# A change to a kernel

A Trainium2 kernel in raw Bass. Each change is traced through the code before it is run; then its result is given, and at the end why.

## The inputs

From the reference program:

~~~python
kernel_name = 'mk_gnn_resnorm_d2_gnn_r8_28f723'
~~~

The reference program's inputs, by name, type and shape:

~~~text
x: float32 [6250, 128]
src: int32 [100000]
dst: int32 [100000]
edge_weight: float32 [100000]
L0_gnn_W1: float32 [128, 128]
L0_gnn_b1: float32 [128]
L0_gnn_W2: float32 [256, 128]
L0_gnn_b2: float32 [128]
L0_gnn_W3: float32 [128, 128]
L0_gnn_b3: float32 [128]
L1_gnn_W: float32 [128, 128]
L1_gnn_b: float32 [128]
~~~

## The kernel

This version passes the check below. Parts that the changes do not touch are left out, as marked.

~~~python
import concourse.bass as bass
from concourse import mybir
from contextlib import ExitStack
P = 128
D = 128
N = 6250
E = 100000
H = -(-N // P)
NP = P * H
HX = -(-H // 4) * 4
GT = 4
GE = GT * P
TA = 2 * GT
PA = 98
T = PA * TA
EP = T * P
G = T // GT
UN = 4
IT = G // UN
RING = 2 * UN
ITR = G // RING
EPA = TA * P
LASTN = N - (H - 1) * P
LASTE = E - (PA - 1) * EPA
CH = 7
CN = CH * P
XL = 16
CROWS = NP + P
NACC = GT
NB = -(-H // GT)
CB = CROWS // P
NBB = -(-CB // GT)
ZR = 4 * P
SPLIT = 4
EPS = 1e-5
AHEAD = RING - 1
WEIGHTS, CONSTS = 6, 12
assert SPLIT * CH % GT == 0 and H == CH * CH and G % UN == 0 and ZR % P == 0 and 0 < LASTE <= EPA and 0 < LASTN <= P
ALU = mybir.AluOpType
ACT = mybir.ActivationFunctionType
AX_X = mybir.AxisListType.X
F32 = mybir.dt.float32
I32 = mybir.dt.int32
U8 = mybir.dt.uint8
U16 = mybir.dt.uint16
def gnn_kernel(nc, x, src, dst, edge_weight, W1, b1, W2, b2, W3, b3, WL, bL, out):
    ds = bass.ds
    IOA = bass.IndirectOffsetOnAxis
    with ExitStack() as ctx:
        def sb(name, shape, dt=F32):
            return ctx.enter_context(nc.sbuf_tensor(name, shape, dt))
        def psum(name, shape):
            return ctx.enter_context(nc.psum_tensor(name, shape, F32))
        def sem(name):
            return ctx.enter_context(nc.semaphore(name))
        def dram(name, shape, dt=F32):
            return nc.dram_tensor(name, shape, dt, kind="Internal").ap()
        q_tab = dram("q_tab", [NP, D])
        c_tab = dram("c_tab", [CROWS, D])
        seg_tab = dram("seg_tab", [EP, D])
        acc_tab = [dram(f"acc_tab{k}", [CROWS, D]) for k in range(NACC)]
        dst_tab = dram("dst_tab", [T, P])
        base_tab = dram("base_tab", [1, T], I32)
        seg_row_tab = dram("seg_row_tab", [G, 2, GE], U8)
        src_row_tab = dram("src_row_tab", [G, GE], U16)
        ident = sb("ident", [P, P])
        before = sb("before", [P, P])
        after = sb("after", [P, P])
# ... lines 69 to 88 left out
        bl_bc = sb("bl_bc", [P, D])
        whole = sb("whole", [P, 3 * HX * D + 8 * EPA])
        x_sb, p_sb, q_sb = (whole[:, k * HX * D:(k + 1) * HX * D].rearrange("p (h d) -> p h d", d=D) for k in range(3))
        edge_part = [whole[0:PA, 3 * HX * D + k * EPA:3 * HX * D + (k + 1) * EPA] for k in range(8)]
        dst_i, src_i = (a.bitcast(I32) for a in edge_part[0:2])
        dst_f, cid, src_f, cont, w_a, rel = edge_part[2:]
        qg = whole[:, 3 * HX * D:3 * HX * D + RING * GE].rearrange("p (r t d) -> p r t d", t=GT, d=D)
        acc_sb = [whole[:, c * NACC * CH * D:(c + 1) * NACC * CH * D].rearrange("p (h d) -> p h d", d=D) for c in range(CH)]
        prev_i = sb("prev_i", [PA, 1], I32)
        prev_f = sb("prev_f", [PA, 1])
        cid_off = sb("cid_off", [PA, 1])
        base_f = sb("base_f", [PA, TA])
        base_i = sb("base_i", [PA, TA], I32)
        opens = rel
        rel_u8 = sb("rel_u8", [PA, EPA], U8)
        cont_u8 = sb("cont_u8", [PA, EPA], U8)
        src_u16 = sb("src_u16", [PA, EPA], U16)
        base_row = sb("base_row", [1, T], I32)
        lasts = sb("lasts", [PA, TA + 1])
        prev_c = sb("prev_c", [PA, CH])
        last_c = sb("last_c", [PA, CH])
        src_t = sb("src_t", [P, T])
        src_ti = sb("src_ti", [P, T + AHEAD * GT], I32)
        rel_t = sb("rel_t", [P, T])
        w_t = sb("w_t", [P, T])
        to_trash = sb("to_trash", [P, T])
        rows = q_sb
        x1 = p_sb
        compact_T = [q_sb, x_sb]
        compact = p_sb
        res = q_sb
        tile_of = sb("tile_of", [P, H])
        tile_i = sb("tile_i", [P, H], I32)
        tile_less = sb("tile_less", [P, 2, CH, TA])
        tile_in = sb("tile_in", [P, H])
        below = sb("below", [P, H])
        start = sb("start", [P, H + 1])
        full = sb("full", [P, H])
        in_col = sb("in_col", [P, H])
        col_full = sb("col_full", [P, H])
        col_off = sb("col_off", [P, H])
        col_off_i = sb("col_off_i", [P, HX], I32)
        end_i = sb("end_i", [P, H], I32)
        tmp_h = sb("tmp_h", [P, H])
        part = sb("part", [P, CH, 6])
        mv = sb("mv", [P, H, 2])
        std = sb("std", [P, H])
        rstd = sb("rstd", [P, H])
        shift_by = sb("shift_by", [P, H])
        eps = sb("eps", [P, 1])
        src_idx = sb("src_idx", [P, RING, GT], I32)
        row_bc = sb("row_bc", [P, UN, 2 * GE], U8)
        win = sb("win", [P, UN, GT, D])
        spare_rows = sb("spare_rows", [P, CH, D])
        oh = sb("oh", [P, 2, GE])
        junk = sb("junk", [P, GT, P])
        dup = sb("dup", [P, GT])
        move = sb("move", [P, GT])
        m1 = sb("m1", [P, 2, GE])
        m2 = sb("m2", [P, 2, GE])
        run = sb("run", [P, 2, GE])
        run_e = sb("run_e", [P, UN, GT, D])
        sel = m2
        msg = run_e
        halves = lambda a: a[:, :, :, :].rearrange("p (s a) b d -> p s (a b d)", s=2)
        above = halves(run_e)
        node_oh = halves(win)
        xT = oh
        cols_of = lambda a: [a[:, k * D:(k + 1) * D] for k in range(a.shape[1] // D)]
        hot = [c for a in (win[:, :, :, :].rearrange("p a t d -> p (a t d)"), oh[:, :, :].rearrange("p a e -> p (a e)"),
                           run[:, :, :].rearrange("p a e -> p (a e)"), junk[:, :, :].rearrange("p t d -> p (t d)"),
                           run_e[:, :, :, :].rearrange("p a t d -> p (a t d)")) for c in cols_of(a)]
        hot_late = len(hot) - UN * GT
        m1_ps = psum("m1_ps", [P, 2, GE])
        z_ps = psum("z_ps", [P, 2, GE])
        t_ps = psum("t_ps", [P, 2, GE])
        s_ps = psum("s_ps", [P, 2, GE])
        by_col = lambda a: a[:, :, :].rearrange("p a (b d) -> p (a b) d", d=D)
        by_block = lambda a: a.rearrange("p (b d) -> p b d", d=D)
        place_ps = [m1_ps[:, 0, :], m1_ps[:, 1, :], z_ps[:, 0, :], z_ps[:, 1, :]]
        pq_banks = [t_ps, z_ps]
        tile_ps = [t_ps, t_ps, s_ps]
# ... lines 171 to 182 left out
        opens_done, cid_sum = sem("opens_done"), sem("cid_sum")
        tabs_ready, dst_st, tabs_st = sem("tabs_ready"), sem("dst_st"), sem("tabs_st")
        base_ld = sem("base_ld")
        src_ready, tr_out, tr_copied = sem("src_ready"), sem("tr_out"), sem("tr_copied")
# ... lines 187 to 189 left out
        node_oh_done, lasts_ps, tile_found = sem("node_oh_done"), sem("lasts_ps"), sem("tile_found")
        tile_rows = [sem(f"tile_rows{k}") for k in range(len(edge_rows))]
        start_done, start_next = sem("start_done"), sem("start_next")
        full_done, full_sum = sem("full_done"), sem("full_sum")
        places_done, hot_done, mid_ps, mid_sb, placed_ps, placed = map(
            sem, ("places_done", "hot_done", "mid_ps", "mid_sb", "placed_ps", "placed"))
        blocks_ps, blocks_act, blocks_dve, c_first, c_st = map(sem, ("blocks_ps", "blocks_act", "blocks_dve", "c_first", "c_st"))
        idx_done = sem("idx_done")
# ... lines 198 to 214 left out
        def grp(i, r, n=UN):
            return n * i + r
        def i_of(i, r, n=UN):
            return n // UN * i + r // UN
        def runs(i, r, n=UN):
            return not isinstance(i, int) or 0 <= n * i + r < G
        def old(i, r, n=UN):
            return not isinstance(i, int) or n * i + r >= 0
        def batch(b):
            return range(b * GT, min(H, (b + 1) * GT))
        def block_batch(k):
            return slice(k * GT, min(CB, (k + 1) * GT))
        def blocks_read(eng, stage, k):
            if k % 2 == 0:
                eng.wait_ge(blocks_act, stage * -(-NBB // 2) + k // 2 + 1)
            else:
                eng.wait_ge(blocks_dve, stage * (NBB // 2) + k // 2 + 1)
        node = lambda a: a.rearrange("(h p) d -> p h d", p=P)
        block = ctx.enter_context(nc.Block())
        @block.gpsimd
        def _(pool):
# ... lines 236 to 246 left out
            nc.gpsimd.iota(iota_f[:], pattern=[[1, P]], base=0, channel_multiplier=0, **kw).then_inc(consts, 1)
            nc.gpsimd.iota(trash[:], pattern=[[0, 1]], base=NP, channel_multiplier=1, **kw).then_inc(consts, 1)
            pool.wait_ge(consts_a, 5)
            nc.gpsimd.affine_select(out=ident[:], in_=ident[:], compare_op=ALU.not_equal, fill=1.0, base=0,
# ... lines 251 to 259 left out
            pool.wait_ge(wt_ld, 16 * WEIGHTS)
            nc.gpsimd.tensor_tensor(wpq[:, 0, :], w2[:, 0, :], w2[:, 1, :], ALU.subtract).then_inc(wpq_done, 1)
            nc.gpsimd.tensor_copy(wpq[:, 1, :], w2[:, 1, :]).then_inc(wpq_done, 1)
            nc.gpsimd.memset(zeros[:], 0.0).then_inc(zeros_set, 1)
            pool.wait_ge(dst_st, 16)
            for c in range(CH):
                k = c % len(edge_rows)
                pool.wait_ge(tile_found, c + 1)
                if c >= len(edge_rows):
                    pool.wait_ge(counted, c - len(edge_rows) + 1)
                for h in range(CH):
                    pool.indirect_dma_start(edge_rows[k][:, h, :], None, dst_tab[:, :],
                                            IOA(ap=tile_i[:, c * CH + h:c * CH + h + 1], axis=0)).then_inc(tile_rows[k], 16)
            pool.wait_ge(q_st, 16 * (HX // GT))
            def gather(i, r):
                pool.wait_ge(idx_done, grp(i, r, RING) + 1)
                if old(i, r - RING, RING):
                    pool.wait_ge(m1_done, grp(i, r - RING, RING) + 1)
                pool.sem_inc(pool_waited, 1)
                for j in range(GT):
                    pool.indirect_dma_start(qg[:, r, j, :], None, q_tab[:, :],
                                            IOA(ap=src_idx[:, r, j:j + 1], axis=0)).then_inc(q_ld[r], 16)
# ... lines 282 to 288 left out
            for s in range(UN):
                pool.wait_ge(run_st[s], 16 * IT)
            for h in range(H):
                pool.indirect_dma_start(rows[:, h, :], None, seg_tab[:, :],
                                        IOA(ap=end_i[:, h:h + 1], axis=0)).then_inc(seg_ld[h // CH], 16)
            pool.wait_ge(late_ld, 32)
            for c in range(CH):
                cols = slice(c * CH, (c + 1) * CH)
                pool.wait_ge(x1_done, c + 1)
                nc.gpsimd.tensor_tensor(res[:, cols, :], x1[:, cols, :], bl_bc[:, :].unsqueeze(1).to_broadcast([P, CH, D]), ALU.add).then_inc(res_done, 1)
            pool.wait_ge(acc_zero, 16 * (1 + (NACC - 1) * -(-CROWS // ZR)))
            pool.wait_ge(res_st, 16 * CH)
            def scatter(i, r):
                pool.wait_ge(idx_done, G + AHEAD + grp(i, r) + 1)
                pool.wait_ge(msg_ev, grp(i, r) + 1)
                for j in range(GT):
                    if old(i, r - 1):
                        pool.wait_ge(acc_add[j], 16 * grp(i, r))
                    pool.sem_inc(pool_waited, 1)
                    pool.indirect_dma_start(acc_tab[j][:, :], IOA(ap=src_idx[:, r, j:j + 1], axis=0), msg[:, r, j, :], None,
                                            compute_op=ALU.add).then_inc(acc_add[j], 16)
            for r in range(UN):
                scatter(0, r)
            with pool.Fori(1, IT) as i:
                for r in range(UN):
                    scatter(i, r)
            for c in range(CH):
                pool.wait_ge(acc_ld[c], 16 * NACC)
                a = acc_sb[c]
                nc.gpsimd.tensor_tensor(a[:, 0:CH, :], a[:, 0:CH, :], a[:, CH:2 * CH, :], ALU.add).then_inc(half_sum, 1)
        @block.sync
        def _(sp):
            ev = lambda a: a[0:(PA - 1) * EPA].rearrange("(p j) -> p j", j=EPA)
            tail = lambda a: a[(PA - 1) * EPA:E].rearrange("(a j) -> a j", a=1)
            cut = 96
            sp.dma_start(dst_i[0:cut, :], ev(dst)[0:cut, :]).then_inc(dst_ld, 16)
            sp.wait_ge(pads_set, 2)
            sp.dma_start(prev_i[1:PA, :], ev(dst)[:, EPA - 1:EPA], allow_slow_non_contiguous=True).then_inc(dst_ld, 16)
            sp.dma_start(dst_i[cut:PA - 1, :], ev(dst)[cut:PA - 1, :]).then_inc(dst_ld, 16)
            sp.dma_start(dst_i[PA - 1:PA, 0:LASTE], tail(dst)).then_inc(dst_ld, 16)
            sp.wait_ge(pads_set, 4)
            for a, sbuf, s in ((src, src_i, src_ld), (edge_weight, w_a, w_ld)):
                sp.dma_start(sbuf[0:cut, :], ev(a)[0:cut, :]).then_inc(s, 16)
                sp.dma_start(sbuf[cut:PA - 1, :], ev(a)[cut:PA - 1, :]).then_inc(s, 16)
                sp.dma_start(sbuf[PA - 1:PA, 0:LASTE], tail(a)).then_inc(s, 16)
            sp.wait_ge(tabs_ready, 1)
            sp.dma_start(dst_tab.rearrange("(p k) e -> p (k e)", p=PA), dst_f[:, :]).then_inc(dst_st, 16)
            sp.wait_ge(tabs_ready, 2)
            sp.dma_start(base_tab.rearrange("a (p k) -> p (a k)", p=PA), base_i[:, :], allow_slow_non_contiguous=True).then_inc(base_ld, 16)
            for a, sbuf in ((seg_row_tab[:, 0, :], rel_u8), (seg_row_tab[:, 1, :], cont_u8), (src_row_tab, src_u16)):
                sp.dma_start(a.rearrange("(p q) e -> p q e", p=PA), sbuf[:, :].rearrange("p (q e) -> p q e", e=GE)).then_inc(tabs_st, 16)
            sp.wait_ge(base_ld, 16)
            sp.dma_start(base_row[:, :], base_tab[:, :]).then_inc(base_ld, 16)
            for k in range(HX // GT):
                sp.wait_ge(pq_sb, 2 * k + 2)
                b = min(H, (k + 1) * GT)
                sp.dma_start(node(q_tab[k * GT * P:b * P, :]), q_sb[:, k * GT:b, :]).then_inc(q_st, 16)
            sp.wait_ge(tabs_st, 48)
            sp.wait_ge(base_ld, 32)
            def bases(i):
                return nc.values_load_multi_w_load_instructions(
                    base_row[0:1, ds(UN * GT * i, UN * GT)], engines=bass.OrderedEngineSet([mybir.EngineType.SP]), min_val=0, max_val=NP,
                    skip_runtime_bounds_check_because="a count of segments opened before a tile is below the count of nodes")[1]
            def windows(r, base, sems):
                for j in range(GT):
                    sp.dma_start(win[:, r, j, :], c_tab[ds(base[r * GT + j], P), :]).then_inc(sems[r], 16)
            def store_compact(stage, sems):
                first = bases(0)
                for k in range(NBB):
                    if k == UN:
                        sp.wait_ge(c_first, 16 * (stage + 1))
                        windows(0, first, sems)
                    b = block_batch(k)
                    blocks_read(sp, stage, k)
                    sp.dma_start(node(c_tab[b.start * P:b.stop * P, :]), compact[:, b, :]).then_inc(c_st if k else c_first, 16)
                sp.wait_ge(c_st, 16 * (NBB - 1) * (stage + 1))
                for r in range(1, UN):
                    windows(r, first, sems)
            def rows0(i, r):
                sp.dma_start(row_bc[:, r, :], seg_row_tab.rearrange("g a e -> g (a e)")[ds(grp(i, r), 1), :].to_broadcast([P, 2 * GE])).then_inc(row_ld[r], 16)
            def rows1(i, r):
                sp.dma_start(row_bc[:, r, :].bitcast(U16), src_row_tab[ds(grp(i, r), 1), :].to_broadcast([P, GE])).then_inc(row2_ld[r], 16)
            sp.wait_ge(counted, CH)
            for r in range(UN):
                rows0(0, r)
            store_compact(0, win_ld)
            def load0(i, r, base):
                sp.wait_ge(run_done, grp(i, r - UN) + 1)
                sp.sem_inc(sp_waited, 1)
                rows0(i, r)
                sp.wait_ge(m1_done, grp(i, r - UN) + 1)
                windows(r, base, win_ld)
            with sp.Fori(1, IT) as i:
                base = bases(i)
                for r in range(UN):
                    load0(i, r, base)
            spans = [(acc_tab[0], NP, P)] + [(acc_tab[k], a, min(ZR, CROWS - a)) for k in range(1, NACC) for a in range(0, CROWS, ZR)]
            sp.wait_ge(zeros_set, 1)
            for c in range(CH):
# ... lines 388 to 390 left out
            for c in range(CH):
                sp.wait_ge(res_done, c + 1)
                sp.dma_start(node(acc_tab[0][0:NP, :])[:, c * CH:(c + 1) * CH, :], res[:, c * CH:(c + 1) * CH, :]).then_inc(res_st, 16)
            sp.wait_ge(run_done, G)
            for r in range(UN):
                rows1(0, r)
            store_compact(1, win2_ld)
            def load1(i, r, base):
                sp.wait_ge(dup_done, grp(i, r - UN) + 1)
                sp.sem_inc(sp_waited, 1)
                rows1(i, r)
                sp.wait_ge(msg_done, grp(i, r - UN) + 1)
                windows(r, base, win2_ld)
# ... lines 404 to 409 left out
            for c in range(CH):
                for k in range(NACC):
                    sp.dma_start(acc_sb[c][:, k * CH:(k + 1) * CH, :], node(acc_tab[k][0:NP, :])[:, c * CH:(c + 1) * CH, :]).then_inc(acc_ld[c], 16)
            for c in range(CH):
                sp.wait_ge(out_done, c + 1)
                w = CH - (c == CH - 1)
                sp.dma_start(node(out[c * CN:c * CN + w * P, :]), acc_sb[c][:, 0:w, :]).then_inc(out_st, 16)
            sp.dma_start(out[(H - 1) * P:N, :], acc_sb[CH - 1][0:LASTN, CH - 1, :]).then_inc(out_st, 16)
            sp.wait_ge(out_st, 16 * (CH + 1))
        @block.scalar
        def _(act):
            for sbuf, a in ((w1[:], W1), (w2[:], W2.rearrange("(k p) d -> p k d", p=P)), (wl[:], WL),
                            (bias[:, 0:1], b1.rearrange("(p a) -> p a", a=1)), (bias[:, 1:2], b2.rearrange("(p a) -> p a", a=1)),
                            (bias[:, 2:3], b3.rearrange("(p a) -> p a", a=1))):
                act.dma_start(sbuf, a).then_inc(wt_ld, 16)
            for k in range(len(x_ld) - 1):
                act.dma_start(x_sb[:, k * XL:(k + 1) * XL, :], node(x[k * XL * P:(k + 1) * XL * P, :])).then_inc(x_ld[k], 16)
            act.wait_ge(pads_set, 5)
            act.dma_start(x_sb[0:LASTN, H - 1, :], x[(H - 1) * P:N, :]).then_inc(x_ld[-1], 16)
            act.dma_start(w3[:], W3).then_inc(late_ld, 16)
            act.dma_start(bl_bc[:], bL.rearrange("(a d) -> a d", a=1).to_broadcast([P, D])).then_inc(late_ld, 16)
            act.wait_ge(wT_ps, 2)
            nc.scalar.activation(wT[:, :, :], z_ps[:, 0, 0:2 * D].rearrange("p (k d) -> p k d", d=D), ACT.Copy).then_inc(wT_sb, 1)
            act.wait_ge(wf_ps, 1)
            nc.scalar.activation(wf[:, :, :], z_ps[:, 1, 0:2 * D].rearrange("p (k d) -> p k d", d=D), ACT.Copy).then_inc(wf_sb, 1)
            nc.scalar.activation(bias12[:], z_ps[:, 1, 2 * D:2 * D + 1], ACT.Identity, bias=bias[:, 1:2]).then_inc(wf_sb, 1)
            def xT_copy(k):
                act.wait_ge(xT_ps, k + 1)
                if k >= 2:
                    act.wait_ge(pq_ps, 2 * (k - 1))
                nc.scalar.activation(xT[:, k % 2, :], m1_ps[:, k % 2, :], ACT.Copy).then_inc(xT_sb, 1)
            def pq_copy(k):
                for a, to in enumerate((p_sb, q_sb)):
                    act.wait_ge(pq_ps, 2 * k + a + 1)
                    nc.scalar.activation(to[:, k * GT:(k + 1) * GT, :], by_block(pq_banks[k % 2][:, a, :]), ACT.Copy).then_inc(pq_sb, 1)
            for k in range(HX // GT + 1):
                if k < HX // GT:
                    xT_copy(k)
                if k >= 1:
                    pq_copy(k - 1)
            def place(stage, b):
                banks = place_ps if stage == 0 else place_ps[2:]
                to = compact_T[stage][:, :, :].rearrange("p h d -> p (h d)")
                _, offs = nc.values_load_multi_w_load_instructions(
                    col_off_i[0:1, b * GT:(b + 1) * GT], engines=bass.OrderedEngineSet([mybir.EngineType.Activation]), min_val=0, max_val=NP,
                    skip_runtime_bounds_check_because="a count of full nodes in the columns before is below the count of nodes")
                act.wait_ge(placed_ps, stage * NB + b + 1)
                for j, h in enumerate(batch(b)):
                    if stage * H + h > 0:
                        act.wait_ge(placed, stage * H + h)
                    nc.scalar.activation(to[:, ds(offs[j], P)], banks[b % len(banks)][:, j * P:(j + 1) * P], ACT.Copy).then_inc(placed, 1)
            def copy_blocks(stage):
                if stage == 1:
                    act.wait_ge(res_done, CH)
                for k in range(0, NBB, 2):
                    b = block_batch(k)
                    act.wait_ge(blocks_ps, stage * NBB + k + 1)
                    nc.scalar.activation(compact[:, b, :], block_ps[k % 4][:, 0:b.stop - b.start, :], ACT.Copy).then_inc(blocks_act, 1)
            act.wait_ge(q_st, 16 * (HX // GT))
            for b in range(NB):
                act.wait_ge(places_done, 1 + (batch(b)[0] >= SPLIT * CH))
                place(0, b)
            copy_blocks(0)
            def relu_1(i, r):
                s = r % 2
                act.wait_ge(m1_done, grp(i, r) + 1)
                if old(i, r - 2):
                    act.wait_ge(z_done, grp(i, r - 2) + 1)
                nc.scalar.activation(m1[:, s, :], m1_ps[:, s, :], ACT.Relu, bias=bias12[:]).then_inc(relu1, 1)
            def relu_2(i, r):
                s = r % 2
                act.wait_ge(z_done, grp(i, r) + 1)
                if old(i, r - 2):
                    act.wait_ge(run_done, grp(i, r - 2) + 1)
                nc.scalar.activation(m2[:, s, :], z_ps[:, s, :], ACT.Relu, bias=bias[:, 2:3]).then_inc(relu2, 1)
            def store(i, r):
                act.wait_ge(t_done, grp(i, r) + 1)
                if old(i, r - UN):
                    act.wait_ge(run_st[r % UN], 16 * i_of(i, r))
                nc.scalar.activation(run_e[:, r % UN, :, :], t_ps[:, r % 2, :].rearrange("p (t d) -> p t d", d=D), ACT.Copy).then_inc(run_ev, 1)
                act.wait_ge(run_ev, grp(i, r) + 1)
                act.dma_start(seg_tab.rearrange("(g t e) d -> g e t d", e=P, t=GT)[ds(grp(i, r), 1)].rearrange("a e t d -> (a e) t d"),
                              run_e[:, r % UN, :, :]).then_inc(run_st[r % UN], 16)
            def step0(i, r):
                for part, lag in ((relu_1, 0), (relu_2, 1), (store, 3)):
                    if runs(i, r - lag):
                        part(i, r - lag)
            for r in range(UN):
                step0(0, r)
            with act.Fori(1, IT) as i:
                for r in range(UN):
# ... lines 501 to 503 left out
            def roots(n, c):
                act.wait_ge(var_done, n * CH + c + 1)
                cols = slice(c * CH, (c + 1) * CH)
                nc.scalar.activation(std[:, cols], mv[:, cols, 1], ACT.Sqrt, bias=eps[:]).then_inc(std_done, 1)
            def middle(b):
                act.wait_ge(mid_ps, b + 1)
                if b >= 2:
                    act.wait_ge(placed_ps, NB + b - 1)
                w = len(batch(b)) * P
                nc.scalar.activation(m1[:, b % 2, 0:w], m1_ps[:, b % 2, 0:w], ACT.Copy).then_inc(mid_sb, 1)
            roots(0, 0)
            for c in range(CH):
# ... lines 516 to 524 left out
            def mix_ev(i, r):
                s = r % 2
                act.wait_ge(mt_done, grp(i, r) + 1)
                if old(i, r - 2):
                    act.wait_ge(msg_done, grp(i, r - 2) + 1)
                nc.scalar.activation(m1[:, s, :], m1_ps[:, s, :], ACT.Copy).then_inc(mt_ev, 1)
            def message_ev(i, r):
                s = r % 2
                act.wait_ge(msg_done, grp(i, r) + 1)
                if old(i, r - UN):
                    for k in range(NACC):
                        act.wait_ge(acc_add[k], 16 * (grp(i, r - UN) + 1))
                nc.scalar.activation(msg[:, r % UN, :, :], z_ps[:, s, :].rearrange("p (t d) -> p t d", d=D), ACT.Copy).then_inc(msg_ev, 1)
            def step1(i, r):
                if runs(i, r):
                    mix_ev(i, r)
                if runs(i, r - 1):
                    message_ev(i, r - 1)
            for r in range(UN):
                step1(0, r)
            with act.Fori(1, IT) as i:
                for r in range(UN):
                    step1(i, r)
            step1(IT, 0)
            for c in range(CH):
                roots(1, c)
                act.wait_ge(rstd_done, CH + c + 1)
                for h in range(CH):
                    k = c * CH + h
                    last = nc.scalar.activation(acc_sb[c][:, h, :], acc_sb[c][:, h, :], ACT.Identity, bias=shift_by[:, k:k + 1], scale=rstd[:, k:k + 1])
                last.then_inc(out_done, 1)
        @block.vector
        def _(dve):
            chain = [0]
            def link(ins):
                chain[0] += 1
                ins.then_inc(dve_own, 1)
                dve.wait_ge(dve_own, chain[0])
            V = nc.vector
            V.memset(prev_i[:], -1).then_inc(pads_set, 1)
            V.memset(dst_i[96:PA, LASTE:], N).then_inc(pads_set, 1)
            V.memset(src_i[96:PA, LASTE:], N).then_inc(pads_set, 1)
            V.memset(w_a[96:PA, LASTE:], 0.0).then_inc(pads_set, 1)
            V.memset(x_sb[:, H - 1:HX, :], 0.0).then_inc(pads_set, 1)
            V.memset(src_ti[:, T:], 0)
            V.memset(col_off_i[:, H:], 0)
            link(V.memset(start[:, H:H + 1], 0.0))
            dve.wait_ge(dst_ld, 64)
            V.tensor_copy(dst_f[:], dst_i[:]).then_inc(tabs_ready, 1)
            dve.wait_ge(tabs_ready, 1)
            link(V.tensor_copy(prev_f[:], prev_i[:]))
            dve.wait_ge(consts, CONSTS)
            V.tensor_copy(lasts[:, 0:TA], dst_f[:, :].rearrange("p (k e) -> p k e", e=P)[:, :, P - 1])
            V.tensor_scalar(prev_c[:], chunk_at[0:PA, :], -1.0, prev_f[:], ALU.mult, ALU.add)
            link(V.tensor_scalar(last_c[:], chunk_at[0:PA, :], -1.0, dst_f[:, EPA - 1:EPA], ALU.mult, ALU.add))
            def node_partition(c):
                s = c % 2
                if c >= 2:
                    dve.wait_ge(lasts_ps, c - 1)
                link(V.tensor_scalar(above[0:PA, s, 0:CN], iota_n[0:PA, :], prev_c[:, c:c + 1], None, ALU.is_gt))
                V.scalar_tensor_tensor(node_oh[0:PA, s, 0:CN], iota_n[0:PA, :], last_c[:, c:c + 1], above[0:PA, s, 0:CN],
                                       ALU.is_le, ALU.mult).then_inc(node_oh_done, 1)
            def node_tile(c):
                cols = slice(c * CH, (c + 1) * CH)
                less = tile_less[:, c % 2, :, :]
                dve.wait_ge(lasts_ps, c + 1)
                found = lasts_v(c)
                link(V.tensor_tensor(less, found[:, :, 0:TA], node_id[:, cols].unsqueeze(2).to_broadcast([P, CH, TA]), ALU.is_lt))
                link(V.tensor_reduce(tile_in[:, cols], less, axis=AX_X, op=ALU.add))
                link(V.tensor_tensor(tile_of[:, cols], tile_in[:, cols], found[:, :, TA], ALU.add))
                V.tensor_copy(tile_i[:, cols], tile_of[:, cols]).then_inc(tile_found, 1)
            for c in range(CH + 1):
                if c < CH:
                    node_partition(c)
                if c >= 1:
                    node_tile(c - 1)
            V.tensor_tensor(cont[:, 1:], dst_f[:, 1:], dst_f[:, :EPA - 1], ALU.is_equal)
            link(V.tensor_tensor(cont[:, 0:1], dst_f[:, 0:1], prev_f[:], ALU.is_equal))
            V.tensor_copy(cont_u8[:], cont[:])
            link(V.tensor_scalar(opens[:], cont[:], -1.0, 1.0, ALU.mult, ALU.add))
            V.tensor_tensor_scan(cid[:], opens[:], opens[:], 0.0, ALU.add, ALU.max).then_inc(opens_done, 1)
            dve.wait_ge(src_ld, 48)
            V.tensor_copy(src_f[:], src_i[:]).then_inc(src_ready, 1)
            V.tensor_copy(src_u16[:], src_i[:])
            dve.wait_ge(cid_sum, 1)
            link(V.tensor_scalar(cid_off[:], s_ps[0:PA, 0, 0:1], -1.0, None, ALU.add))
            link(V.tensor_scalar(cid[:], cid[:], cid_off[:], None, ALU.add))
            cidv = cid[:, :].rearrange("p (k e) -> p k e", e=P)
            V.tensor_copy(base_i[:], cidv[:, :, 0])
            link(V.tensor_copy(base_f[:], cidv[:, :, 0]))
            link(V.tensor_tensor(rel[:, :].rearrange("p (k e) -> p k e", e=P), cidv,
                                 base_f[:, :].unsqueeze(2).to_broadcast([PA, TA, P]), ALU.subtract))
            V.tensor_copy(rel_u8[:], rel[:]).then_inc(tabs_ready, 1)
            def count(c):
                k = c % len(edge_rows)
                dve.wait_ge(tile_rows[k], 16 * CH * (c // len(edge_rows) + 1))
                if c >= 2:
                    dve.wait_ge(counted, c - 1)
                for h in range(CH):
                    n = c * CH + h
                    last = V.tensor_scalar(above[:, c % 2, h * P:(h + 1) * P], edge_rows[k][:, h, :], node_id[:, n:n + 1], None,
                                           ALU.is_lt, ALU.add, accum_out=below[:, n:n + 1])
                last.then_inc(counted, 1)
            def places(n, a, b, known):
                new = slice((0, SPLIT * CH + CH)[n], known)
                cols = slice(a, b)
                dve.wait_ge(counted, -(-known // CH))
                V.scalar_tensor_tensor(start[:, new], tile_of[:, new], float(P), below[:, new], ALU.mult, ALU.add).then_inc(start_done, 1)
                dve.wait_ge(start_next, n + 1)
                V.tensor_tensor(full[:, cols], end_ps[:, cols], start[:, cols], ALU.is_gt).then_inc(full_done, 1)
                V.tensor_scalar(end_i[:, cols], end_ps[:, cols], -1.0, 0.0, ALU.add, ALU.max)
                dve.wait_ge(full_sum, n + 1)
                link(V.tensor_copy(col_full[:, cols], col_full_ps[:, cols]))
                link(V.tensor_tensor_scan(col_off[:, cols], col_full[:, cols], col_full[:, cols], col_off[:, a - 1:a] if a else 0.0, ALU.add, ALU.max))
                V.tensor_tensor(col_off_i[:, cols], col_off[:, cols], col_full[:, cols], ALU.subtract)
                link(V.scalar_tensor_tensor(in_col[:, cols], in_col_ps[:, cols], 1.0, full[:, cols], ALU.add, ALU.mult))
                V.tensor_scalar(in_col[:, cols], in_col[:, cols], -1.0, None, ALU.add).then_inc(places_done, 1)
                dve.wait_ge(places_done, n + 1)
            def one_hots(columns):
                for h in columns:
                    V.tensor_scalar(hot[h], iota_f[:], in_col[:, h:h + 1], None, ALU.is_equal).then_inc(hot_done, 1)
            def copy_blocks(stage):
                if stage == 1:
                    dve.wait_ge(res_done, CH)
                for k in range(1, NBB, 2):
                    b = block_batch(k)
                    dve.wait_ge(blocks_ps, stage * NBB + k + 1)
                    V.tensor_copy(compact[:, b, :], block_ps[k % 4][:, 0:b.stop - b.start, :]).then_inc(blocks_dve, 1)
            def by_tile(n, outs):
                dve.wait_ge(tr_out, n + 1)
                for a in range(2):
                    for o in outs:
                        last = V.tensor_copy(o.rearrange("p (q k) -> p k q", k=TA)[:, 4 * a:4 * a + 4, :],
                                             tile_ps[n][:, a, :].rearrange("p (b q) -> p b q", q=P)[:, :, 0:PA])
                last.then_inc(tr_copied, 1)
            def indices(i, r):
                V.tensor_copy(src_idx[:, r % RING, :], src_ti[:, ds(GT * grp(i, r, RING), GT)]).then_inc(idx_done, 1)
            for c in range(SPLIT + 1):
                count(c)
            places(0, 0, SPLIT * CH, (SPLIT + 1) * CH)
            one_hots(range(SPLIT * CH))
            by_tile(0, [src_t[:, :], src_ti[:, 0:T]])
            dve.wait_ge(tr_copied, 1)
            for r in range(RING):
                indices(0, r)
            for c in range(SPLIT + 1, CH):
                count(c)
            places(1, SPLIT * CH, H, H)
            one_hots(range(SPLIT * CH, H))
            def one_hot(i, r):
                s = r % 2
                dve.wait_ge(row_ld[r % UN], 16 * (i_of(i, r, RING) + 1))
                if old(i, r - 2, RING):
                    dve.wait_ge(m1_done, grp(i, r - 2, RING) + 1)
                V.tensor_scalar(oh[:, s, :], row_bc[:, r % UN, 0:GE], iota_p[:], None, ALU.is_equal).then_inc(oh_done, 1)
            def scan(i, r):
                s = r % 2
                dve.wait_ge(relu2, grp(i, r, RING) + 1)
                if old(i, r - 2, RING):
                    dve.wait_ge(t_done, grp(i, r - 2, RING) + 1)
                first = 0.0
                if old(i, r - 1, RING):
                    dve.wait_ge(run_done, grp(i, r, RING))
                    first = run[:, 1 - s, GE - 1:GE]
                V.tensor_tensor_scan(run[:, s, :], row_bc[:, r % UN, GE:2 * GE], m2[:, s, :], first, ALU.mult, ALU.max).then_inc(run_done, 1)
            def step0(i, r):
                if runs(i, r, RING):
                    if old(i, r - 1, RING):
                        dve.wait_ge(q_ld[(r - 1) % RING], 16 * GT * (i + (r - 1) // RING + 1))
                        indices(i, r + AHEAD)
                    one_hot(i, r)
                if runs(i, r - 2, RING):
                    scan(i, r - 2)
            copy_blocks(0)
            by_tile(1, [w_t[:, :]])
            by_tile(2, [rel_t[:, :]])
            V.tensor_scalar(to_trash[:], src_t[:], -1.0, trash[:], ALU.mult, ALU.add)
            for r in range(RING):
                step0(0, r)
# ... lines 704 to 708 left out
            def moments(c, v):
                for h in range(CH):
                    last = V.bn_stats(part[:, h, :], v[:, h, :])
                link(last)
                for h in range(CH):
                    last = V.bn_aggr(mv[:, c * CH + h, :], part[:, h, :])
                last.then_inc(var_done, 1)
            def scales(n, c):
                cols = slice(c * CH, (c + 1) * CH)
                dve.wait_ge(std_done, n * CH + c + 1)
                link(V.reciprocal(rstd[:, cols], std[:, cols]))
                V.scalar_tensor_tensor(shift_by[:, cols], mv[:, cols, 0], -1.0, rstd[:, cols], ALU.mult, ALU.mult).then_inc(rstd_done, 1)
            dve.wait_ge(m1_done, G)
            dve.wait_ge(t_done, G)
# ... lines 723 to 726 left out
            for c in range(CH):
                cols = slice(c * CH, (c + 1) * CH)
                dve.wait_ge(seg_ld[c], 16 * CH)
                for h in range(c * CH, (c + 1) * CH):
                    last = V.scalar_tensor_tensor(x1[:, h, :], rows[:, h, :], full[:, h:h + 1], x_sb[:, h, :], ALU.mult, ALU.add)
                last.then_inc(x1_sum, 1)
                dve.wait_ge(x1_sum, c + 1)
                moments(c, x1[:, cols, :])
                scales(0, c)
                dve.wait_ge(rstd_done, c + 1)
                for h in range(c * CH, (c + 1) * CH):
                    last = V.tensor_scalar(x1[:, h, :], x1[:, h, :], rstd[:, h:h + 1], shift_by[:, h:h + 1], ALU.mult, ALU.add)
                last.then_inc(x1_done, 1)
            copy_blocks(1)
            def selections(i, r):
# ... lines 742 to 745 left out
                V.tensor_tensor(oh[:, s, :].rearrange("p (t c) -> p t c", c=P), iota_f[:, :].unsqueeze(1).to_broadcast([P, GT, P]),
                                rel_t[:, ds(GT * grp(i, r), GT)].unsqueeze(2).to_broadcast([P, GT, P]), ALU.is_equal)
                src16 = row_bc[:, r, :].bitcast(U16)
                tile_src = lambda j: (src16[:, j * P:(j + 1) * P], src_t[:, ds(GT * grp(i, r) + j, 1)])
                for j in range(GT):
                    row, col = tile_src(j)
                    last = V.tensor_scalar(sel[:, s, j * P:(j + 1) * P], row, col, w_t[:, ds(GT * grp(i, r) + j, 1)], ALU.is_equal, ALU.mult)
                last.then_inc(sel_done, 1)
                if old(i, r - 1):
# ... lines 755 to 759 left out
            def accumulator_rows(i, r):
                dve.wait_ge(dup_done, grp(i, r) + 1)
                V.scalar_tensor_tensor(move[:], dup[:], 0.5, to_trash[:, ds(GT * grp(i, r), GT)], ALU.is_gt, ALU.mult).then_inc(move_done, 1)
                if old(i, r - UN):
                    for k in range(NACC):
                        dve.wait_ge(acc_add[k], 16 * (grp(i, r - UN) + 1))
                dve.wait_ge(move_done, grp(i, r) + 1)
                V.tensor_tensor(src_idx[:, r, :], move[:], src_t[:, ds(GT * grp(i, r), GT)], ALU.add).then_inc(idx_done, 1)
            def step1(i, r):
                selections(i, r)
                accumulator_rows(i, r)
# ... lines 771 to 775 left out
            for c in range(CH + 1):
                if c < CH:
                    a = acc_sb[c]
                    dve.wait_ge(acc_ld[c], 16 * NACC)
                    V.tensor_tensor(a[:, 2 * CH:3 * CH, :], a[:, 2 * CH:3 * CH, :], a[:, 3 * CH:4 * CH, :], ALU.add).then_inc(other_half, 1)
                if c >= 1:
                    scales(1, c - 1)
                if c < CH:
                    dve.wait_ge(half_sum, c + 1)
                    dve.wait_ge(other_half, c + 1)
                    V.tensor_tensor(a[:, 0:CH, :], a[:, 0:CH, :], a[:, 2 * CH:3 * CH, :], ALU.add).then_inc(acc_sum, 1)
                    dve.wait_ge(acc_sum, c + 1)
                    moments(c, a[:, 0:CH, :])
        @block.tensor
        def _(pe):
            mm = nc.tensor.matmul
            pe.wait_ge(consts, CONSTS)
            def node_lasts(c):
                pe.wait_ge(node_oh_done, c + 1)
                if c >= 2:
                    pe.wait_ge(tile_found, c - 1)
                for h in range(CH):
                    last = mm(lasts_v(c)[:, h, :], lhsT=node_oh[0:PA, c % 2, h * P:(h + 1) * P], rhs=lasts[:], start=True, stop=True)
                last.then_inc(lasts_ps, 1)
            def x_transposed(k):
                if k * GT % XL == 0:
                    pe.wait_ge(x_ld[k * GT // XL], 16)
                if k >= 2:
                    pe.wait_ge(xT_sb, k - 1)
                for j in range(GT):
                    last = nc.tensor.transpose(m1_ps[:, k % 2, j * P:(j + 1) * P], x_sb[:, k * GT + j, :], ident[:])
                last.then_inc(xT_ps, 1)
            def p_and_q(k):
                pe.wait_ge(xT_sb, k + 1)
                for a in range(2):
                    if k >= 2:
                        pe.wait_ge(pq_sb, 2 * (k - 2) + a + 1)
                    for j in range(GT):
                        last = mm(pq_banks[k % 2][:, a, j * D:(j + 1) * D], lhsT=xT[:, k % 2, j * P:(j + 1) * P], rhs=wf[:, a, :],
                                  start=True, stop=True)
                    last.then_inc(pq_ps, 1)
            def by_tile(n, a):
                for k in range(TA):
                    last = nc.tensor.transpose(tile_ps[n][:, k // GT, k % GT * P:k % GT * P + PA], a[:, k * P:(k + 1) * P], ident[0:PA, 0:PA])
                last.then_inc(tr_out, 1)
# ... lines 821 to 828 left out
            mm(z_ps[:, 1, 2 * D:2 * D + 1], lhsT=w2[:, 0, :], rhs=bias[:, 0:1], start=True, stop=True).then_inc(wf_ps, 1)
            for k in range(HX // GT + 1):
                for c in (2 * k, 2 * k + 1):
                    if 2 <= c < CH:
                        node_lasts(c)
                if k == 5:
                    pe.wait_ge(opens_done, 1)
                    pe.wait_ge(tile_found, CH)
                    mm(s_ps[0:PA, 0, 0:1], lhsT=after[0:PA, 0:PA], rhs=cid[:, EPA - 1:EPA], start=True, stop=True).then_inc(cid_sum, 1)
                if k < HX // GT:
                    x_transposed(k)
                if k == 1:
                    pe.wait_ge(wf_sb, 2)
                if k >= 1:
                    p_and_q(k - 1)
            pe.wait_ge(pq_sb, 2 * (HX // GT))
            pe.wait_ge(src_ready, 1)
            by_tile(0, src_f)
            def places(n, a, b):
                pe.wait_ge(start_done, n + 1)
                mm(end_ps[:, a:b], lhsT=shift[:], rhs=start[:, a:b], start=True, stop=False)
                mm(end_ps[:, a:b], lhsT=corner[:], rhs=start[:, a + 1:b + 1], start=False, stop=True).then_inc(start_next, 1)
                pe.wait_ge(full_done, n + 1)
                mm(in_col_ps[:, a:b], lhsT=after[:], rhs=full[:, a:b], start=True, stop=True)
                mm(col_full_ps[:, a:b], lhsT=ones[:], rhs=full[:, a:b], start=True, stop=True).then_inc(full_sum, 1)
            def place(stage, b, banks):
                src = (p_sb, x1)[stage]
                pe.wait_ge(hot_done, stage * H + batch(b)[-1] + 1)
                for j, h in enumerate(batch(b)):
                    last = mm(banks[b % len(banks)][:, j * P:(j + 1) * P], lhsT=src[:, h, :], rhs=hot[h], start=True, stop=True)
                return last
            def blocks(stage):
                pe.wait_ge(placed, (stage + 1) * H)
                for k in range(NBB):
                    if k >= 4:
                        blocks_read(pe, stage, k - 4)
                    b = block_batch(k)
                    for j in range(b.start, b.stop):
                        last = nc.tensor.transpose(block_ps[k % 4][:, j - b.start, :], compact_T[stage][:, j, :], ident[:])
                    last.then_inc(blocks_ps, 1)
            pe.wait_ge(tabs_ready, 2)
            places(0, 0, SPLIT * CH)
            for b in range(NB):
                if b * GT == SPLIT * CH:
                    pe.wait_ge(places_done, 1)
                    places(1, SPLIT * CH, H)
                if b >= len(place_ps):
                    pe.wait_ge(placed, (b - len(place_ps) + 1) * GT)
                place(0, b, place_ps).then_inc(placed_ps, 1)
            pe.wait_ge(tr_copied, 1)
# ... lines 879 to 884 left out
            def gathered(i, r):
                s = r % 2
                pe.wait_ge(q_ld[r], 16 * GT * (i + 1))
                pe.wait_ge(win_ld[r % UN], 16 * GT * (i_of(i, r, RING) + 1))
                pe.wait_ge(oh_done, grp(i, r, RING) + 1)
                if old(i, r - 2, RING):
                    pe.wait_ge(relu1, grp(i, r - 2, RING) + 1)
                for j in range(GT):
                    c = slice(j * P, (j + 1) * P)
                    mm(m1_ps[:, s, c], lhsT=qg[:, r, j, :], rhs=ident[:], start=True, stop=False)
                    last = mm(m1_ps[:, s, c], lhsT=win[:, r % UN, j, :], rhs=oh[:, s, c], start=False, stop=True)
                last.then_inc(m1_done, 1)
            pe.wait_ge(late_ld, 32)
            def second(i, r):
                s = r % 2
                pe.wait_ge(relu1, grp(i, r, RING) + 1)
                if old(i, r - 2, RING):
                    pe.wait_ge(relu2, grp(i, r - 2, RING) + 1)
                mm(z_ps[:, s, :], lhsT=w3[:], rhs=m1[:, s, :], start=True, stop=True).then_inc(z_done, 1)
            def by_edge(i, r):
                s = r % 2
                pe.wait_ge(run_done, grp(i, r, RING) + 1)
                if old(i, r - 2, RING):
                    pe.wait_ge(run_ev, grp(i, r - 2, RING) + 1)
                for j in range(GT):
                    c = slice(j * P, (j + 1) * P)
                    last = nc.tensor.transpose(t_ps[:, s, c], run[:, s, c], ident[:])
                last.then_inc(t_done, 1)
            def step0(i, r):
                for part, lag in ((gathered, 0), (second, 1), (by_edge, 3)):
                    if runs(i, r - lag, RING):
                        part(i, r - lag)
# ... lines 917 to 923 left out
            def product(b):
                pe.wait_ge(mid_sb, b + 1)
                if b >= 2:
                    pe.wait_ge(placed, H + (b - 1) * GT)
                w = len(batch(b)) * P
                mm(place_ps[2 + b % 2][:, 0:w], lhsT=wlT[:], rhs=m1[:, b % 2, 0:w], start=True, stop=True).then_inc(placed_ps, 1)
            for b in range(NB):
# ... lines 931 to 938 left out
            def mix(i, r):
                s = r % 2
                pe.wait_ge(sel_done, grp(i, r) + 1)
                if old(i, r - 2):
                    pe.wait_ge(mt_ev, grp(i, r - 2) + 1)
                for j in range(GT):
                    c = slice(j * P, (j + 1) * P)
                    last = mm(m1_ps[:, s, c], lhsT=oh[:, s, c], rhs=sel[:, s, c], start=True, stop=True)
                last.then_inc(mt_done, 1)
            def message(i, r):
                s = r % 2
                pe.wait_ge(mt_ev, grp(i, r) + 1)
                pe.wait_ge(win2_ld[r % UN], 16 * GT * (i_of(i, r) + 1))
                if old(i, r - 2):
                    pe.wait_ge(msg_ev, grp(i, r - 2) + 1)
                for j in range(GT):
                    c = slice(j * P, (j + 1) * P)
                    last = mm(z_ps[:, s, c], lhsT=m1[:, s, c], rhs=win[:, r % UN, j, :], start=True, stop=True)
                last.then_inc(msg_done, 1)
            def step1(i, r):
                if runs(i, r):
                    mix(i, r)
                if runs(i, r - 1):
                    message(i, r - 1)
# ... lines 963 to 968 left out
_INS = ["x", "src", "dst", "edge_weight", "L0_gnn_W1", "L0_gnn_b1", "L0_gnn_W2", "L0_gnn_b2", "L0_gnn_W3", "L0_gnn_b3",
        "L1_gnn_W", "L1_gnn_b"]
def kernel(**inputs):
# ... lines 972 to 976 left out
    for name in _INS:
        a = np.ascontiguousarray(inputs[name])
        arrays[f"in_{name}_dram"] = a
        args.append(nc.dram_tensor(f"in_{name}_dram", a.shape, mybir.dt.from_np(a.dtype), kind="ExternalInput").ap())
    out = nc.dram_tensor("out_dram", (N, D), F32, kind="ExternalOutput").ap()
# ... lines 982 to 985 left out
~~~

## The check

Each version is built for the chip and then run in the instruction-level simulator with its race detector on. The run must end, and the outputs must be finite and agree with the reference within bounds. A version can fail by a data race, a semaphore race, a deadlock, NaN or inf, wrong values, a read of memory that it has not written, or a refusal by the build. The simulator fills memory that was never written with NaN and refuses most reads of bytes that still belong to an earlier tile.

## Change 1, to the kernel above

~~~diff
--- before.py
+++ after.py
@@ -326,13 +326,13 @@
             sp.dma_start(prev_i[1:PA, :], ev(dst)[:, EPA - 1:EPA], allow_slow_non_contiguous=True).then_inc(dst_ld, 16)
             sp.dma_start(dst_i[cut:PA - 1, :], ev(dst)[cut:PA - 1, :]).then_inc(dst_ld, 16)
             sp.dma_start(dst_i[PA - 1:PA, 0:LASTE], tail(dst)).then_inc(dst_ld, 16)
+            sp.wait_ge(tabs_ready, 1)
+            sp.dma_start(dst_tab.rearrange("(p k) e -> p (k e)", p=PA), dst_f[:, :]).then_inc(dst_st, 16)
             sp.wait_ge(pads_set, 4)
             for a, sbuf, s in ((src, src_i, src_ld), (edge_weight, w_a, w_ld)):
                 sp.dma_start(sbuf[0:cut, :], ev(a)[0:cut, :]).then_inc(s, 16)
                 sp.dma_start(sbuf[cut:PA - 1, :], ev(a)[cut:PA - 1, :]).then_inc(s, 16)
                 sp.dma_start(sbuf[PA - 1:PA, 0:LASTE], tail(a)).then_inc(s, 16)
-            sp.wait_ge(tabs_ready, 1)
-            sp.dma_start(dst_tab.rearrange("(p k) e -> p (k e)", p=PA), dst_f[:, :]).then_inc(dst_st, 16)
             sp.wait_ge(tabs_ready, 2)
             sp.dma_start(base_tab.rearrange("a (p k) -> p (a k)", p=PA), base_i[:, :], allow_slow_non_contiguous=True).then_inc(base_ld, 16)
             for a, sbuf in ((seg_row_tab[:, 0, :], rel_u8), (seg_row_tab[:, 1, :], cont_u8), (src_row_tab, src_u16)):
@@ -455,8 +455,6 @@
                     skip_runtime_bounds_check_because="a count of full nodes in the columns before is below the count of nodes")
                 act.wait_ge(placed_ps, stage * NB + b + 1)
                 for j, h in enumerate(batch(b)):
-                    if stage * H + h > 0:
-                        act.wait_ge(placed, stage * H + h)
                     nc.scalar.activation(to[:, ds(offs[j], P)], banks[b % len(banks)][:, j * P:(j + 1) * P], ACT.Copy).then_inc(placed, 1)
             def copy_blocks(stage):
                 if stage == 1:
~~~

### Trace

1. Hunk one moves the wait `sp.wait_ge(tabs_ready, 1)` and the store of `dst_f` to `dst_tab` (`dst_st`, +16) ahead of the six loads into `src_i` and `w_a`. Hunk two deletes, in the ScalarE `place`, `if stage * H + h > 0: act.wait_ge(placed, stage * H + h)`. It touches `placed`, the destinations `q_sb` and `x_sb`, and the `place_ps` banks.

2. Can the earlier wait block for ever? VectorE does `V.tensor_copy(dst_f[:], dst_i[:]).then_inc(tabs_ready, 1)` after five pad memsets, one linked memset of `start` and `dve.wait_ge(dst_ld, 64)`. Four loads of `dst` give 4 × 16 = 64, and all four are issued before the moved wait. Their own gate, `pads_set` 2, comes from the first two memsets. No `src_ld` or `w_ld` stands before that copy, so there is no cycle.

3. Is the value of `tabs_ready` ambiguous? The first increment is the `dst_f` copy. The second is `rel_u8`, much later on the same engine, after `src_ld` 48. SP issues the `src` loads after seeing 1, so VectorE reaches 2. The order holds.

4. Are the moved store and loads safe? The store reads `dst_f` (`edge_part[2]`), written only by the copy it waited for. `src_i` and `w_a` are other slices of `whole`. The loads keep `pads_set` 4, needed because LASTE = 100000 − 97·1024 = 672 and the memsets start at partition 96, which the loads overwrite. Pool still waits on `dst_st` 16 before reading `dst_tab`, and its later `qg` writes over `dst_f` follow that wait.

5. Hunk two: who else used the deleted waits? PE waits `placed` at (b − 3)·4 before bank reuse in stage 0: b = 4 needs 4, b = 12 needs 36. The total is 49 for `blocks(0)`. Each copy still increments by one, and the Trainium skill's PSUM page states that ScalarE's queue is strict FIFO. The copies still wait on `placed_ps`: b = 0 needs 1, b = 12 needs 13. In stage 1 `placed_ps` runs 14 to 26, and `product` waits 49 + (b − 1)·4. The PSUM handover still stands.

6. Can the first stage 1 copy meet stage 0 work? The deleted value there was 49. Stage 1 writes `x_sb`, stage 0 wrote `q_sb`. PE's `blocks(0)` waited `placed` 49 and the later work follows it, so nothing is lost there.

7. Do copies overlap each other? The destination is `to[:, ds(offs[j], P)]`, always 128 columns wide. `offs` is `col_off − col_full`, so neighbours differ by the number of full nodes in a column. If column h has 120 full nodes at offset 0, copy 0 writes 0..127 and copy 1 writes 120..247. Columns 120..127 are written twice, and the later write must win. The deleted wait was what ordered this explicitly.

8. Does the overlap occur? With N = 6250 and E = 100000 the mean is 16 edges per node. For uniformly drawn destinations an empty node has odds near e^−16, about 0.0007 expected over all nodes. Then offsets are 0, 128, ..., 6016, 6144 and are disjoint. The last column holds nodes 6144..6271, where 6251 and above are empty, but no copy follows it in the stage. The draw of `dst` is not printed, so a skewed graph could give overlap.

9. Would an overlap give wrong values? ScalarE's FIFO order would leave the later copy's columns in place, so a value error is unlikely. The check would more likely report an unordered write pair. `count` in the same kernel waits on `counted` before rewriting `above`, which shows care over same-engine rewrites.

10. Does a register-held offset alone count as overlap? `store` writes `seg_tab` at `ds(grp(i, r), 1)` with up to four stores in flight on different `run_st` entries, rows disjoint only by actual index. That points to actual addresses, though it is DRAM rather than SBUF.

11. Weighing: the `dst_tab` move closes by `dst_ld` 64. The riskiest access is the neighbouring copies into `compact_T`, closed by `offs` stepping 128 when every column is full. An empty node in columns 0..47 would make it a write-write race. The forecast is a narrow pass, with a data race as the alternative.

Verdict before the run: it passes the check (chance of passing: 53 in 100).

### Result

The version failed with a data race.

~~~text
RaceCondition: Single-core race (core 0)
WRITE(whole) without proper synchronization with prior op WRITE(whole) which is Activation instruction #83, but this WRITE is only synchronized with Activation instructions through #70.
Prior Instruction I-2145 : ACT Activation out=[dt.float32@whole_set:R[Activation_tmp_2143][[28160, 128], [1, 128]]] in=[dt.float32@z_ps_set+512:[[1024, 128], [1, 128]], 0, 1, 0] func=ActivationFunctionType.Copy  update:S[placed]++1
Current Instruction I-2152 : ACT Activation out=[dt.float32@whole_set:R[Activation_tmp_2150][[28160, 128], [1, 128]]] in=[dt.float32@z_ps_set+640:[[1024, 128], [1, 128]], 0, 1, 0] func=ActivationFunctionType.Copy  update:S[placed]++1
~~~

## Trying a fix

Steps 7 and 9 found it. At stage 0 `b` = 7, bank `z_ps`+512, columns 28 and 29 are #83 and I-2152; `placed` 16 through PE covers only #70, column 15. Column 28 must hold an empty node. Each copy must wait for its predecessor.

~~~diff
--- before.py
+++ after.py
@@ -456,4 +456,6 @@
                 act.wait_ge(placed_ps, stage * NB + b + 1)
                 for j, h in enumerate(batch(b)):
+                    if h > 0:
+                        act.wait_ge(placed, stage * H + h)
                     nc.scalar.activation(to[:, ds(offs[j], P)], banks[b % len(banks)][:, j * P:(j + 1) * P], ACT.Copy).then_inc(placed, 1)
             def copy_blocks(stage):
~~~

Within a stage every copy now waits for the count its predecessor reaches, so overlapping windows are ordered in both stages. The wait on 49 before stage 1 stays deleted: PE waited for 49 in `blocks(0)`, and the later `placed_ps` 14 carries that order back. No count changes and no wait depends on later work. The early `dst_tab` store stays; the small risk is a fault there that the first message hid. Chance of passing: 94 in 100.

The patched version passed the check.

The run confirms that ordering copies within a stage suffices in this check, with step 6's deletion of the wait for 49 kept; the patched version was not run on a chip. It puts back 96 of the 97 deleted waits. That column 28 holds an empty node is inferred: the message gives no offsets, but earlier copies of one batch, which had no wait between them either, drew no report, so the detector goes by the bytes written. The moved store was not tested alone.

## Why change 1 failed

The deciding rule comes from the message: ScalarE's place in one queue does not count as synchronization between two writes of its own, so a semaphore wait or an explicit drain has to order writes that overlap. Before change 1, `act.wait_ge(placed, stage * H + h)` held each copy until the one before it had completed, whatever `offs` contained. PE's waits on `placed` before reusing a bank carry order only from earlier batches, and nothing stands between two copies of one batch.

What a chip would do is unclear: the Trainium skill's PSUM page gives ScalarE a strict FIFO queue. If overlapping writes nevertheless landed in the other order, the earlier copy's trailing columns would overwrite the start of the next block (not run).

The trace in hindsight. Step 7 found the mechanism: "The deleted wait was what ordered this explicitly." Step 8 then set it aside by assuming uniformly drawn destinations, "about 0.0007 expected over all nodes", although, as the step itself says, the draw of `dst` is not printed; its disjoint offsets did not hold in this run. Step 11 rested the forecast of a pass on that.

The printed code speaks against it: `full`, `in_col` and `col_off` exist to pack around empty nodes, so overlapping windows are a case the kernel provides for. Step 9 named the write pair and cited the waits on `counted`, yet did not let them decide.

Step 5 recounts PE's waits correctly, but "The PSUM handover still stands" says nothing about the SBUF destination. Step 6 holds: the patched version leaves out the wait before the first copy of stage 1 and passes. Steps 2 to 4 fit that run too, since the moved `dst_tab` store stayed in it.

To carry over. When a wait is deleted between same-engine writes (TensorE's matmuls apart) to fixed-width windows at packed runtime offsets, assume the windows can overlap unless the printed code fixes the stride, and do not let FIFO issue or a guessed input distribution stand in for the wait.
